# A change to a kernel

A Trainium2 kernel in raw Bass. Each change is traced through the code before it is run; then its result is given, and at the end why.

## The inputs

From the reference program:

~~~python
kernel_name = 'mk_perceiver_d2_seqx_r4_2c8ace'
~~~

The reference program's inputs, by name, type and shape:

~~~text
x: float32 [1, 128, 256]
ctx_768: float32 [1, 12544, 192]
mask_1x1xSxS2_bk0: bool [1, 1, 128, 12544]
L0_xattn_Wq: float32 [256, 256]
L0_xattn_bq: float32 [256]
L0_xattn_Wk: float32 [192, 256]
L0_xattn_bk: float32 [256]
L0_xattn_Wv: float32 [192, 256]
L0_xattn_bv: float32 [256]
L0_xattn_Wo: float32 [256, 256]
L0_xattn_bo: float32 [256]
L0_attn_Wk: float32 [64, 256]
L0_attn_Wv: float32 [64, 256]
L0_attn_Wq: float32 [64, 256]
L0_attn_Wg: float32 [1, 256]
L0_attn_bg: float32 [1]
L0_attn_Wo: float32 [256, 64]
L0_ffn_W1: float32 [1024, 256]
L0_ffn_b1: float32 [1024]
L0_ffn_W2: float32 [256, 1024]
L0_ffn_b2: float32 [256]
L1_xattn_ln_gamma: float32 [256]
L1_xattn_ln_beta: float32 [256]
L1_xattn_Wq: float32 [256, 1024]
L1_xattn_Wkv: float32 [192, 2048]
L1_xattn_Wo: float32 [1024, 256]
L1_xattn_bo: float32 [256]
L1_attn_Wq: float32 [256, 256]
L1_attn_Wk: float32 [256, 256]
L1_attn_Wv: float32 [256, 256]
L1_attn_Wo: float32 [256, 256]
L1_attn_alibi_slopes: float32 [16]
L1_attn_power: float32 [1]
L1_ffn_packed_weight: int32 [16384]
L1_ffn_weight_scale: float32 [1]
L1_ffn_bias: float32 [256]
~~~

## The kernel

This version passes the check below. Parts that the changes do not touch are left out, as marked.

~~~python
from contextlib import ExitStack
import numpy as np
import concourse.bass as bass
from concourse import mybir
F32 = mybir.dt.float32
F32R = mybir.dt.float32r
BF16 = mybir.dt.bfloat16
I32 = mybir.dt.int32
U8 = mybir.dt.uint8
ALU = mybir.AluOpType
ACT = mybir.ActivationFunctionType
AX_X = mybir.AxisListType.X
AX_XY = mybir.AxisListType.XY
P = 128
T = 128
C = 256
CKV = 192
S2 = 12544
H = 16
HQ = H * T
D0 = C // H
D1 = 64
INNER = H * D1
M0 = 64
FF = 4 * C
CH = 896
NCH = S2 // CH
TPC = CH // P
NB = CH // 2
HALVES = 2 * TPC
GROUPS = H // 2
NSUP = NCH // 2
WARM_UP = 14
CLAMP = 10000.0
EPS_LN = 1e-5
BIG = 1.0e30
K_ID, K_TRI, K_ONE, K_DIST, K_SEL, K_HEAD = 0, 128, 256, 384, 512, 640
K_PAR = 648
K_END = 650
R_BV0, R_BO0, R_B2, R_GAM, R_BET, R_BO1, R_FB = range(7)
W_AH, W_AL, W_BH, W_BL = range(4)
X_AH, X_AL, X_B = range(3)
PAIRS = [(W_AH, X_AH), (W_AL, X_AH), (W_AH, X_AL), (W_BH, X_B), (W_BL, X_B)]
KEYS_AT = [0, 1, 2, 3]
VALUES_AT = [4, 5, 6, 7, 8, 9, 10]
K_ORDER = [1 + sorted(KEYS_AT + VALUES_AT).index(u) for u in KEYS_AT]
V_ORDER = [1 + sorted(KEYS_AT + VALUES_AT).index(u) for u in VALUES_AT]
TURNS = ["x0", "o0", "x1", "x2", "x3", "x4", "o4", "x5"]
UNITS = 2 * H
SLOTS = 4
def pair_order(extra):
    order = []
    for h in range(H):
        order += [("above", h), ("base", h)] + extra.get(h, [])
    return order
FULL = pair_order({2: [("keys", 0)], 5: [("keys", 1)], 8: [("diff", 0)], 11: [("diff", 1)]})
LAST = pair_order({1: [("key0", 0)], 4: [("key0", 1)], 7: [("value0", 0)], 9: [("value0", 1)],
                   11: [("value0", 2)], 13: [("value0", 3)]})
def unit_bank(order, kind, i):
    return 2 * (order.index((kind, i)) % 4)
def turn(tag):
    return TURNS.index(tag) + 1
class Signals(dict):
    def __init__(self, nc, ctx):
        super().__init__()
        self.nc, self.ctx = nc, ctx
    def __missing__(self, name):
        self[name] = self.ctx.enter_context(self.nc.semaphore(name))
        return self[name]
def perceiver(nc, a, out):
    with ExitStack() as ctx:
        S = Signals(nc, ctx)
        def sb(name, shape, dt=F32):
            return ctx.enter_context(nc.sbuf_tensor(name, shape, dt))
        ps = ctx.enter_context(nc.psum_tensor("ps", [P, 8, 512], F32))
        raw = sb("raw", [P, 2, CH])
        ct = sb("ct", [P, 2, 3, CH], F32R)
        khl = sb("khl", [P, 2, 2, CH], F32R)
        ks = sb("ks", [P, 2 * GROUPS * CH], F32R)
        ks_v = ks[:, :].rearrange("p (b g n) -> p b g n", b=2, g=GROUPS)
        qs = sb("qs", [P, HQ], F32R)
# ... lines 82 to 91 left out
        wraw = sb("wraw", [P, 2, 2, C])
        k0_at = 2 * GROUPS * CH - HQ - 4 * CH
        qn = ks[:, k0_at:k0_at + HQ].rearrange("p (h q) -> p h q", h=H)
        kn = [ks[:, k0_at + HQ:].rearrange("p (e t n) -> p e t n", e=2, t=2),
              ks[:, 0:4 * CH].rearrange("p (e t n) -> p e t n", e=2, t=2)]
        qp = ks[:, k0_at - 8 * T:k0_at].rearrange("p (l t e q) -> p l t e q", l=2, t=2, e=2)
        qp_raw = v17[:, 1024:1024 + 4 * T].rearrange("p (t e q) -> p t e q", t=2, e=2)
# ... lines 99 to 101 left out
        scrap = v17[:, 0:1024].bitcast(BF16)
        stage = pr_flat[:, 0:SLOTS * CH].rearrange("p (i k n) -> p i k n", i=SLOTS, k=2)
        con = sb("con", [P, K_END])
        rows = sb("rows", [P, 7, C])
# ... lines 106 to 134 left out
        on = sb("on", [P, C])
# ... lines 136 to 150 left out
        negm = khl[:, 1, :, :]
        junk = pr_flat[:, 0:2 * CH].rearrange("p (i j n) -> p i j n", i=2, j=2)
        wv1raw = v17[:, 0:2048].rearrange("p (k n) -> p k n", k=2)
        v1 = v17[:, 0:2048].rearrange("p (b n) -> p b n", b=2)
# ... lines 155 to 157 left out
        wraw_flat = wraw[:, :, :, :].rearrange("p i k n -> p (i k n)")
        mk4 = wraw[:, 0, :, :].rearrange("p k n -> p (k n)")[:, 0:2 * CH // 4].bitcast(I32)
        mq4 = wraw[:, 1, :, :].rearrange("p k n -> p (k n)")[:, 0:2 * CH // 4].bitcast(I32)
        mflat4 = ffw[:, 0:S2 // 4].bitcast(I32)
        mk = mk4.bitcast(U8).rearrange("p (b t q) -> p b t q", b=2, t=TPC)
        mq = mq4.bitcast(U8).rearrange("p (b n) -> p b n", b=2)
        mflat = mflat4.bitcast(U8)
        ident = con[:, K_ID:K_ID + P]
        tri = con[:, K_TRI:K_TRI + P]
        ones = con[:, K_ONE:K_ONE + P]
        dist = con[:, K_DIST:K_DIST + P]
        headsel = con[:, K_HEAD:K_HEAD + 8]
        def bank(b, n=1):
            return ps[:, b:b + n, :].rearrange("p b n -> p (b n)")
        ctx_t = a["ctxT"]
        block = ctx.enter_context(nc.Block())
        @block.sync
        def _(sp):
            def load(dst, src, name):
                sp.dma_start(dst, src).then_inc(S[name], 16)
            def carry_wait():
                sp.sem_inc(S["carried"], 1)
            load(x[:, :], a["x"], "ld_x")
            load(con[:, :], a["constants"], "ld_con")
            load(wq0[:, 0:2, :], a["Wq0"].rearrange("(k p) n -> p k n", k=2), "ld_wq0")
            load(wq0[0:1, 2, :], a["bq0"], "ld_wq0")
            load(wraw[:, 0, :, :], a["Wk0"].rearrange("(k p) n -> p k n", k=2), "ld_wkv0")
            load(wraw[:, 1, :, :], a["Wv0"].rearrange("(k p) n -> p k n", k=2), "ld_wkv0")
            load(bk0[:, :], a["bk0"], "ld_wkv0")
            def load_max0(c, first):
                if not first:
                    sp.wait_ge(S["m0_split"], c)
                load(raw[:, 0, :], ctx_t[0:P, bass.ds(c * CH, CH)], "m0_raw")
                load(raw[0:64, 1, :], ctx_t[P:CKV, bass.ds(c * CH, CH)], "m0_raw")
            load_max0(0, True)
            load(mflat4, a["mask_q"], "ld_mask")
            for r, name in ((R_BV0, "bv0"), (R_BO0, "bo0"), (R_B2, "b2"), (R_GAM, "gamma"),
                            (R_BET, "beta"), (R_BO1, "bo1"), (R_FB, "fbias")):
                load(rows[:, r, :], a[name].partition_broadcast(P).rearrange("p o n -> p (o n)"), "ld_rows")
            load(wo0[:, :, :], a["Wo0"].rearrange("(k p) n -> p k n", k=2), "ld_small")
            load(a0w[:, :, :], a["A0"].rearrange("(k p) n -> p k n", k=2), "ld_small")
            load(a0wo[:, :], a["A0o"], "ld_small")
            load(nbg[:, :], a["bg"].partition_broadcast(P).rearrange("p o n -> p (o n)"), "ld_small")
            load(b1c[:, :], a["b1"], "ld_small")
            load(slp[:, 0:H], a["slopes"].partition_broadcast(P).rearrange("p o n -> p (o n)"), "ld_small")
            load(slp[:, H:H + 1], a["power"].partition_broadcast(P).rearrange("p o n -> p (o n)"), "ld_small")
            load(fsc[:, :], a["fscale"].partition_broadcast(P).rearrange("p o n -> p (o n)"), "ld_small")
            load(pk[:, :, :], a["packed"].rearrange("(k p) n -> p k n", k=2), "ld_small")
            load_max0(1, False)
            sp.wait_ge(S["qp"], 1)
            qs_v = qs[:, :].rearrange("p (t g n) -> p t g n", t=2, g=4)
            for slot, part in ((0, 0), (1, 1), (2, 0)):
                for g in range(4):
                    sp.dma_start(qs_v[32 * slot:32 * slot + 32, :, g, :].bitcast(F32),
                                 qp[32 * g:32 * g + 32, part].rearrange("p t e q -> p t (e q)").bitcast(F32)
                                 ).then_inc(S["qs_rows"], 16)
            load_max0(2, False)
            load_max0(3, False)
            load_max0(4, False)
            load_max0(5, False)
            sp.wait_ge(S["mask_any"], NSUP)
            load(ffw1, a["W1T"].rearrange("(k p) n -> p k n", k=2), "ld_ffw")
            load(ffw2, a["W2T"].rearrange("(k p) n -> p k n", k=8), "ld_ffw")
            with sp.Fori(6, NCH) as c:
                load_max0(c, False)
            def load_sum0(c):
                sp.wait_ge(S["e0_lo"], c + 1)
                load(raw[:, 0, :], ctx_t[0:P, bass.ds(c * CH, CH)], "e0_raw")
                load(raw[0:64, 1, :], ctx_t[P:CKV, bass.ds(c * CH, CH)], "e0_raw")
                load(raw[64:P, 1, :], ctx_t[P:CKV, bass.ds(c * CH, CH)], "e0_raw")
            def stack_keys(c, b):
                sp.wait_ge(S["e0_klo"], 4 * c + 6)
                carry_wait()
                sp.wait_ge(S["e0_score"], HALVES * (c + 1))
                for slot, part in ((0, 0), (1, 0), (2, 1)):
                    for g in range(4):
                        sp.dma_start(ks_v[32 * slot:32 * slot + 32, b, g::4, :].bitcast(F32),
                                     khl[32 * g:32 * g + 32, part, :, :].bitcast(F32)
                                     ).then_inc(S[f"e0_keys{b}"], 16)
            sp.wait_ge(S["m0_split"], NCH)
            load_sum0(0)
            with sp.Fori(0, NCH - 2, 2) as c:
                for b in range(2):
                    load_sum0(c + b + 1)
                    stack_keys(c + b, b)
            load_sum0(NCH - 1)
            stack_keys(NCH - 2, 0)
            stack_keys(NCH - 1, 1)
            sp.wait_ge(S["o0_read"], 1)
            load(wq1, a["Wq1"].rearrange("(k p) n -> p k n", k=2), "ld_w1")
            load(wkt, a["Wkt1"].rearrange("(k p) n -> p k n", k=8), "ld_w1")
            load(wv1raw, a["Wv1"].rearrange("(k p) n -> p k n", k=2), "ld_wv1")
            sp.wait_ge(S["y"], 3)
            load(wo1, a["Wo1"].rearrange("(k p) n -> p k n", k=8), "ld_wo1")
            load(aw, a["A1"].rearrange("(w k p) n -> p w k n", w=4, k=2), "ld_aw")
            sp.wait_ge(S["skips"], 1)
            total = sp.value_load(sup[0:1, 1, NSUP:NSUP + 1], min_val=0, max_val=NSUP)
            with sp.Fori(0, NSUP) as n:
                with sp.If(total - n > 0):
                    s = sp.value_load(sup[0:1, 0, bass.ds(n, 1)], min_val=0, max_val=NSUP - 1)
                    for b in range(2):
                        sp.wait_ge(S["m1_split"], 2 * n + b + 1)
                        load(raw[:, 0, :], ctx_t[0:P, bass.ds((2 * s + b) * CH, CH)], "m1_raw")
                        load(raw[0:64, 1, :], ctx_t[P:CKV, bass.ds((2 * s + b) * CH, CH)], "m1_raw")
                        sp.wait_ge(S["m1_negm"], 2 * n + b + 1)
                        load(mq4[:, b * CH // 4:(b + 1) * CH // 4], a["mask_q"][:, bass.ds((2 * s + b) * (CH // 4), CH // 4)], f"m1_mask{b}")
            sp.wait_ge(S["m1_split"], 2 * total + 1)
            carry_wait()
            with sp.Fori(0, NSUP) as n:
                with sp.If(total - n > 0):
                    s = sp.value_load(sup[0:1, 0, bass.ds(n, 1)], min_val=0, max_val=NSUP - 1)
                    for b in range(2):
                        c = 2 * s + b
                        sp.wait_ge(S["e1_split"], 2 * n + b + 1)
                        load(raw[:, 0, :], ctx_t[0:P, bass.ds(c * CH, CH)], "e1_raw")
                        load(raw[0:64, 1, :], ctx_t[P:CKV, bass.ds(c * CH, CH)], "e1_raw")
                        load(raw[64:P, 1, :], ctx_t[P:CKV, bass.ds(c * CH, CH)], "e1_raw")
                        sp.wait_ge(S["e1_masked"], HALVES * (2 * n + b) + HALVES)
                        carry_wait()
                        load(mk4.rearrange("p (b t q) -> p b t q", b=2, t=TPC)[:, b, :, :], a["mask_k"][bass.ds(c * CH, CH), :]
                             .rearrange("(t p) q -> p t q", p=P), f"e1_mask{b}")
            sp.wait_ge(S["x_done"], 1)
            sp.dma_start(out, x[:, :]).then_inc(S["stored"], 16)
            sp.wait_ge(S["stored"], 16)
        @block.gpsimd
        def _(pool):
            pool.sem_inc(S["e0_lo"], 1)
            pool.sem_inc(S["m1_negm"], 2)
            pool.sem_inc(S["e1_split"], 1)
            def carry_waits(at=2):
                nc.gpsimd.tensor_tensor(pause[:, at:at + 1], pause[:, 1:2], pause[:, 1:2], ALU.add)
            powers = [0]
            def power(x, exponent):
                powers[0] += 1
                pool.wait_ge(S["to_power"], powers[0])
                nc.gpsimd.tensor_tensor(x, x, exponent, ALU.pow).then_inc(S["power"], 1)
            nc.gpsimd.memset(expo[:, 0:1], -0.5).then_inc(S["expo"], 1)
            nc.gpsimd.memset(expo[:, 1:3], 0.5).then_inc(S["expo"], 1)
            nc.gpsimd.memset(pause[:, 1:2], 0.0).then_inc(S["expo"], 1)
            pool.wait_ge(S["expo"], 3)
            power(rstd[:, :], expo[:, 0:1])
            pool.wait_ge(S["power"], 1)
            nc.gpsimd.memset(ks[96:P, 4 * CH:k0_at - 8 * T].bitcast(F32), 1.0).then_inc(S["ks_ones"], 1)
            pool.wait_ge(S["ks_ones"], 1)
            def split_lo0(c, b):
                pool.wait_ge(S["e0_hi"], c + 1)
                pool.wait_ge(S["e0_lo"], c + 1)
                nc.gpsimd.tensor_tensor(ct[:, b, X_AL, :], raw[:, 0, :], ct[:, b, X_AH, :].bitcast(F32),
                                        ALU.subtract).then_inc(S["e0_alo"], 1)
                pool.wait_ge(S["e0_alo"], c + 1)
                nc.gpsimd.tensor_tensor(ct[64:P, b, X_B, :], raw[64:P, 1, :],
                                        ct[64:P, b, X_B, :].bitcast(F32), ALU.subtract
                                        ).then_inc(S["e0_lo"], 1)
            split_lo0(0, 0)
            pool.wait_ge(S["e0_lo"], 2)
            pool.wait_ge(S["m0_head"], UNITS * NSUP)
            nc.gpsimd.memset(ks[96:P, 0:4 * CH].bitcast(F32), 1.0).then_inc(S["ks_ones"], 1)
            pool.wait_ge(S["ks_ones"], 2)
            split_lo0(1, 1)
            pool.wait_ge(S["e0_lo"], 3)
            pool.wait_ge(S["m0_ml"], 1)
            nc.gpsimd.memset(ks[96:P, k0_at - 8 * T:].bitcast(F32), 1.0).then_inc(S["ks_ones"], 1)
            pool.wait_ge(S["ks_ones"], 3)
            with pool.Fori(2, NCH, 2) as c:
                for b in range(2):
                    split_lo0(c + b, b)
            pool.wait_ge(S["thr"], 1)
            pool.wait_ge(S["ld_ffw"], 32)
            pool.wait_ge(S["e0_lo"], NCH + 1)
            for n in range(4):
                w, k = ffw[:, 1024 * n:1024 * n + 1024], n // 2
                nc.gpsimd.tensor_scalar(wraw_flat, w, thr[:, 2 + k:3 + k], None, ALU.is_lt
                                        ).then_inc(S["tern"], 1)
                nc.gpsimd.tensor_scalar(w, w, thr[:, k:k + 1], None, ALU.is_gt).then_inc(S["tern"], 1)
                pool.wait_ge(S["tern"], 3 * n + 2)
                nc.gpsimd.tensor_tensor(w, w, wraw_flat, ALU.subtract).then_inc(S["tern"], 1)
                pool.wait_ge(S["tern"], 3 * n + 3)
            power(rstd[:, :], expo[:, 0:1])
# ... lines 336 to 342 left out
            pool.wait_ge(S["sums_zero"], 1)
            pool.wait_ge(S["e0_proj"], 11 * NCH + 22)
            nc.gpsimd.memset(ct[64:P, :, X_B, :].bitcast(F32), 0.0).then_inc(S["xb_zero"], 1)
            pool.wait_ge(S["xb_zero"], 1)
            pool.wait_ge(S["skips"], 1)
            total = pool.value_load(sup[0:1, 1, NSUP:NSUP + 1], min_val=0, max_val=NSUP)
            with pool.Fori(0, NSUP) as n:
                with pool.If(total - n > 0):
                    for b in range(2):
# ... lines 352 to 358 left out
            carry_waits(3)
            with pool.Fori(0, NSUP) as n:
                with pool.If(total - n > 0):
                    for b in range(2):
# ... lines 363 to 367 left out
                        carry_waits()
                        zeros = lambda rows: pause[0:rows, 1:2].to_broadcast([rows, CH])
                        nc.gpsimd.tensor_tensor(ct[:, b, X_AH, :], raw[:, 0, :], zeros(P), ALU.add
                                                ).then_inc(S["e1_hi"], 1)
                        nc.gpsimd.tensor_tensor(ct[:, b, X_B, :], raw[:, 1, :], zeros(P), ALU.add
                                                ).then_inc(S["e1_hi"], 1)
                        nc.gpsimd.tensor_tensor(x5[0:64, b, :], raw[0:64, 1, :], zeros(64), ALU.add
                                                ).then_inc(S["e1_hi"], 1)
                        pool.wait_ge(S["e1_hi"], 4 * g + 3)
                        nc.gpsimd.tensor_tensor(ct[:, b, X_AL, :], raw[:, 0, :],
                                                ct[:, b, X_AH, :].bitcast(F32), ALU.subtract
                                                ).then_inc(S["e1_hi"], 1)
                        pool.wait_ge(S["e1_hi"], 4 * g + 4)
                        nc.gpsimd.tensor_tensor(ct[64:P, b, X_B, :], raw[64:P, 1, :],
                                                ct[64:P, b, X_B, :].bitcast(F32), ALU.subtract
                                                ).then_inc(S["e1_split"], 1)
            power(rstd[:, :], expo[:, 0:1])
            power(rstd[:, :], expo[:, 0:1])
        @block.scalar
        def _(act):
            act.sem_inc(S["m0_staged"], H)
            act.sem_inc(S["e0_exp"], 2)
            act.sem_inc(S["m1_split"], 1)
            act.sem_inc(S["e1_exp"], 2)
            act.sem_inc(S["e1_v"], 1)
            def transposed(tag, src, dst):
                act.wait_ge(S["turned"], turn(tag))
                nc.scalar.copy(dst, src).then_inc(S["turned_sb"], 1)
            def xnT_copy(tag):
                transposed(tag, ps[:, 0, 0:2 * T], xnT[:, :, :].rearrange("p k t -> p (k t)"))
            act.wait_ge(S["ld_wkv0"], 48)
            for w, i in ((wk0, 0), (wv0, 1)):
                nc.scalar.copy(w[:, W_AH, :], wraw[:, i, 0, :])
                last = nc.scalar.copy(w[:, W_BH, :], wraw[:, i, 1, :])
            last.then_inc(S["w0_hi"], 1)
            xnT_copy("x0")
            def split_max0(c, b):
                act.wait_ge(S["m0_raw"], 32 * (c + 1))
                act.wait_ge(S["m0_proj"], 2 * c + 2)
                nc.scalar.copy(ct[:, b, X_AH, :], raw[:, 0, :])
                nc.scalar.copy(ct[0:64, b, X_B, :], raw[0:64, 1, :]).then_inc(S["m0_split"], 1)
            def base_keys(s, t):
                if t == 0:
                    act.wait_ge(S["m0_head"], UNITS * s)
                act.wait_ge(S["m0_proj"], 4 * s + t + 5)
                at = unit_bank(FULL, "keys", t) if s > 0 else 4 + 2 * t
                nc.scalar.activation(kn[s % 2][:, 0, t, :].rearrange("p (k n) -> p k n", k=2), ps[:, at:at + 2, 0:NB],
                                     ACT.Identity, bias=bk0[:, t:t + 1]).then_inc(S["m0_keys"], 1)
            def split_hi0(c, b):
                act.wait_ge(S["e0_raw"], 48 * (c + 1))
                act.wait_ge(S["e0_proj"], 11 * c + 11)
                nc.scalar.copy(ct[:, b, X_AH, :], raw[:, 0, :])
                nc.scalar.copy(ct[:, b, X_B, :], raw[:, 1, :]).then_inc(S["e0_hi"], 1)
            def above_base(s, h):
                at = unit_bank(FULL if s < NSUP - 1 else LAST, "above", h)
                act.wait_ge(S["m0_head"], UNITS * s + 2 * h + 1 + UNITS)
                act.wait_ge(S["m0_red"], H * s + h - SLOTS + 1 + H)
                nc.scalar.activation(stage[:, h % SLOTS], ps[:, at:at + 2, 0:NB], ACT.Relu
                                     ).then_inc(S["m0_staged"], 1)
            split_max0(0, 0)
            for t in range(2):
                base_keys(0, t)
            split_max0(1, 1)
            split_max0(2, 0)
            split_max0(3, 1)
            for s in range(NSUP - 1):
                for h in range(H):
                    above_base(s, h)
                    if h in (3, 6):
                        base_keys(s + 1, (3, 6).index(h))
                    if h == 8:
                        if s < NSUP - 2:
                            split_max0(2 * s + 4, 0)
                        else:
                            act.wait_ge(S["m0_proj"], 4 * (NSUP - 1) + 6)
                            split_hi0(0, 0)
                    if h == 14 and s < NSUP - 2:
                        split_max0(2 * s + 5, 1)
                if s == 4:
                    act.wait_ge(S["ld_ffw"], 32)
                    for k in range(2):
                        nc.scalar.activation(scrap, ffw[:, 2048 * k:2048 * k + 2048], ACT.Abs,
                                             accum_out=wsum[:, k:k + 1]).then_inc(S["wsum"], 1)
                        act.wait_ge(S["wsum"], k + 1)
            def key_block_hi(c, i, proj, stacked):
                t, n = i // 2, i % 2
                act.wait_ge(S["e0_proj"], proj)
                if stacked is not None and i == 0:
                    act.wait_ge(S[stacked[0]], stacked[1])
                nc.scalar.activation(khl[:, 0, t, n * NB:(n + 1) * NB], ps[:, 5 + i % 2, 0:NB], ACT.Identity,
                                     bias=bk0[:, t:t + 1]).then_inc(S["e0_khi"], 1)
            for h in range(H):
                above_base(NSUP - 1, h)
                if h in (2, 5):
                    t = (2, 5).index(h)
                    at = unit_bank(LAST, "key0", t)
                    act.wait_ge(S["e0_proj"], 22 + 2 * t + 2)
                    nc.scalar.activation(khl[:, 0, t, :].rearrange("p (k n) -> p k n", k=2), ps[:, at:at + 2, 0:NB],
                                         ACT.Identity, bias=bk0[:, t:t + 1]).then_inc(S["e0_khi"], 2)
            act.wait_ge(S["m0_proj"], 4 * NSUP + 4)
            split_hi0(1, 1)
            act.wait_ge(S["m0_row"], 1)
            nc.scalar.copy(qs[96:P, :], bank(0, 4)[96:P, :]).then_inc(S["qs_max"], 1)
            for k in range(2):
                act.wait_ge(S["nm_row"], k + 1)
                nc.scalar.copy(nm[:, 1024 * k:1024 * k + 1024], bank(2 * k, 2)).then_inc(S["nm"], 1)
            def chunk0(c, b, i2, keys, split):
                for u in range(HALVES):
                    g = HALVES * c + u
                    act.wait_ge(S["e0_ok"], g + 1)
                    act.wait_ge(S["e0_pv"], g + 11)
                    nc.scalar.activation(pr[:, (HALVES * b + u) % 4, :], bank(2 * (u % 2), 2), ACT.Exp
                                         ).then_inc(S["e0_exp"], 1)
                    if keys and u - 1 in KEYS_AT:
                        i = KEYS_AT.index(u - 1)
                        key_block_hi(c + 1, i, 22 + 11 * (c + 1) + K_ORDER[i], (f"e0_keys{b}", 192 * (i2 + 1)))
                    if split and u == 9:
                        split_hi0(c + 2, b)
            with act.Fori(0, (NCH - 2) // 2) as i2:
                for b in range(2):
                    chunk0(2 * i2 + b, b, i2, True, True)
            chunk0(NCH - 2, 0, NSUP - 1, True, False)
            chunk0(NCH - 1, 1, NSUP - 1, False, False)
            act.wait_ge(S["e0_pv"], HALVES * NCH + 14)
            nc.scalar.copy(oacc[:, :, :].rearrange("p a q -> p (a q)"), ps[:, 4, :]).then_inc(S["o0_read"], 1)
            def onT_copy(tag):
                transposed(tag, ps[:, 0, 0:2 * T], onT[:, :, :].rearrange("p k t -> p (k t)"))
# ... lines 495 to 499 left out
            nc.scalar.activation(g1[:, 0:1], ps[:, 1, M0:M0 + 1], ACT.Exp, bias=nbg[:, 0:1], scale=-1.0
                                 ).then_inc(S["ga_exp"], 1)
            nc.scalar.copy(on[:, 0:M0], ps[:, 1, 0:M0])
            nc.scalar.copy(onT[0:M0, :, :].rearrange("p k t -> p (k t)"), ps[0:M0, 2, 0:2 * T]
                           ).then_inc(S["ga_kvq"], 1)
            act.wait_ge(S["ga_gate"], 1)
# ... lines 506 to 508 left out
            act.wait_ge(S["ga_reads"], 1)
            nc.scalar.copy(onT[0:M0, 0, :], ps[0:M0, 6, 0:T]).then_inc(S["ga_reads_sb"], 1)
            xnT_copy("x2")
            act.wait_ge(S["ld_wv1"], 16)
            nc.scalar.copy(wv1[:, W_AH, :], wv1raw[:, 0, :])
            nc.scalar.copy(wv1[:, W_BH, :], wv1raw[:, 1, :]).then_inc(S["wv1_hi"], 1)
            xnT_copy("x3")
            for i in range(2):
                act.wait_ge(S["q1_ps"], i + 1)
                nc.scalar.mul(q1[:, 512 * i:512 * i + 512], ps[:, 1 + i, :], D1 ** -0.5).then_inc(S["q1"], 1)
            act.wait_ge(S["qa_ps"], 1)
            nc.scalar.copy(asp[:, 0, :], bank(0, 4)).then_inc(S["qa_hi"], 1)
            act.wait_ge(S["qb_ps"], 1)
            nc.scalar.copy(asp[:, 2, :], bank(4, 4)).then_inc(S["qb_hi"], 1)
            act.wait_ge(S["skips"], 1)
            total = act.value_load(sup[0:1, 1, NSUP:NSUP + 1], min_val=0, max_val=NSUP)
            with act.Fori(0, NSUP) as n:
                with act.If(total - n > 0):
                    for b in range(2):
                        g = 2 * n + b
                        act.wait_ge(S["m1_raw"], 32 * (g + 1))
                        act.wait_ge(S["m1_head"], H * g + H)
                        nc.scalar.copy(ct[:, b, X_AH, :], raw[:, 0, :])
                        nc.scalar.copy(ct[0:64, b, X_B, :], raw[0:64, 1, :]).then_inc(S["m1_split"], 1)
            act.wait_ge(S["m1_row"], 1)
            nc.scalar.copy(asp[64:96, 3, :], bank(0, 4)[64:96, :]).then_inc(S["a5_max"], 1)
            with act.Fori(0, NSUP) as n:
                with act.If(total - n > 0):
                    for b in range(2):
                        g = 2 * n + b
                        for u in range(HALVES):
# ... lines 540 to 545 left out
                            if u % 2 == 0:
                                act.wait_ge(S["e1_vps"], TPC * g + u // 2 + 1)
                                act.wait_ge(S["e1_pv"], k + 2)
                                nc.scalar.copy(v1[:, (TPC * b + u // 2) % 2, :], bank(6, 2)
                                               ).then_inc(S["e1_v"], 1)
            xnT_copy("x4")
            act.wait_ge(S["sa_proj"], 1)
            nc.scalar.copy(onT[:, :, :].rearrange("p k t -> p (k t)"), ps[:, 1, 0:2 * T])
            nc.scalar.copy(v17[:, 0:H * 17].rearrange("p (h d) -> p h d", h=H)[:, :, 0:D0],
                           ps[:, 2, 0:C].rearrange("p (h d) -> p h d", h=H)).then_inc(S["sa_kv"], 1)
            for k in range(2):
# ... lines 557 to 566 left out
        def _(dve):
            V = nc.vector
            steps = [0]
            def link(ins):
                steps[0] += 1
                ins.then_inc(S["dve_step"], 1)
                dve.wait_ge(S["dve_step"], steps[0])
            powers = [0]
            def on_pool(what):
                powers[0] += 1
                dve.sem_inc(S["to_power"], 1)
                dve.wait_ge(S["power"], powers[0])
# ... lines 579 to 587 left out
            def layernorm(tag):
                link(V.bn_stats(st6[:, :], x[:, :]))
                link(V.bn_aggr(mv[:, :], st6[:, :]))
                link(V.tensor_scalar(rstd[:, :], mv[:, 1:2], EPS_LN, None, ALU.add))
                on_pool("rstd")
                steps[0] += 1
                V.tensor_scalar(xn[:, :], x[:, :], mv[:, 0:1], rstd[:, 0:1], ALU.subtract, ALU.mult
                                ).then_inc(S["dve_step"], 1)
                dve.wait_ge(S["dve_step"], steps[0])
            def normed(tag):
                layernorm(tag)
                dve.sem_inc(S["to_turn"], 1)
            def add_to_x(src, row=None):
                if row is not None:
                    link(V.tensor_tensor(x[:, :], x[:, :], rows[:, row, :], ALU.add))
                link(V.tensor_tensor(x[:, :], x[:, :], src, ALU.add))
# ... lines 604 to 633 left out
            def key_differences(s, t, buf, at):
                dve.wait_ge(S["m0_head"], UNITS * s)
                dve.wait_ge(S["m0_keys"], 2 * s + t + 1)
                dve.wait_ge(S["m0_proj"], 4 * s + t + 7)
                V.scalar_tensor_tensor(kn[buf][:, 1, t, :].rearrange("p (k n) -> p k n", k=2), ps[:, at:at + 2, 0:NB],
                                       bk0[:, t:t + 1],
                                       kn[buf][:, 0, t, :].rearrange("p (k n) -> p k n", k=2).bitcast(F32),
                                       ALU.add, ALU.subtract).then_inc(S["m0_diff"], 1)
            def head_max(s, h, order=FULL):
                at = unit_bank(order, "base", h)
                dve.wait_ge(S["m0_head"], UNITS * s + 2 * h + 2 + UNITS)
                dve.wait_ge(S["m0_staged"], H * s + h + 1 + H)
                V.memset(pause2[:, h % 2:h % 2 + 1], 0.0)
                nc.vector.tensor_tensor_reduce(
                    out=stage[:, h % SLOTS], in0=ps[:, at:at + 2, 0:NB], in1=stage[:, h % SLOTS],
                    scale=1.0, scalar=-3.0e38, op0=ALU.add, op1=ALU.max,
                    accum_out=cm[:, h:h + 1]).then_inc(S["m0_red"], 1)
            def merge_max0(s):
                dve.wait_ge(S["m0_red"], H * s + 2 * H)
                V.tensor_tensor(mx[:, :], mx[:, :], cm[:, :], ALU.max).then_inc(S["m0_merge"], 1)
            def any_kept(s):
                if s == 0:
                    dve.wait_ge(S["ld_mask"], 16)
                V.tensor_reduce(cnt[:, s:s + 1], mflat4[:, CH // 2 * s:CH // 2 * (s + 1)], AX_X, ALU.max
                                ).then_inc(S["mask_any"], 1)
            def pair_max0(s, buf, masks=False):
                dve.wait_ge(S["m0_merge"], s + 1)
                for h in range(H):
                    head_max(s, h)
                    if h in (9, 12):
                        t = (9, 12).index(h)
                        key_differences(s + 1, t, 1 - buf, unit_bank(FULL, "diff", t))
                    if masks and 4 <= h < 4 + NSUP:
                        any_kept(h - 4)
                merge_max0(s)
# ... lines 669 to 675 left out
            def key_block_lo(c, i):
                t, n = i // 2, i % 2
                dve.wait_ge(S["e0_khi"], 4 * c + i + 1)
                V.scalar_tensor_tensor(khl[:, 1, t, n * NB:(n + 1) * NB], ps[:, 5 + i % 2, 0:NB],
                                       bk0[:, t:t + 1], khl[:, 0, t, n * NB:(n + 1) * NB].bitcast(F32),
                                       ALU.add, ALU.subtract).then_inc(S["e0_klo"], 1)
# ... lines 682 to 706 left out
            def minus_max(lo_name):
                link(V.tensor_scalar(mx[:, :], mx[:, :], -1.0, None, ALU.mult))
                link(V.tensor_copy(mhi[:, :], mx[:, :]))
                dve.wait_ge(S["ml0"], 1)
                link(V.tensor_copy(ml[:, :, 0], mhi[:, :].bitcast(F32)))
                link(V.tensor_tensor(ml[:, :, 1], mx[:, :], mhi[:, :].bitcast(F32), ALU.subtract))
                dve.sem_inc(S[lo_name], 1)
# ... lines 714 to 726 left out
            def value_tile(c, b, t, proj):
                dve.wait_ge(S["e0_proj"], proj)
                dve.wait_ge(S["e0_pv"], HALVES * c)
                V.tensor_copy(v17_v[:, b, t, :, 0:D0], ps[:, 7, 0:C].rearrange("p (h d) -> p h d", h=H)
                              ).then_inc(S["e0_v"], 1)
# ... lines 732 to 747 left out
            def unpack(s):
                link(V.tensor_scalar(enc[:, :, :], pk[:, :, :], 2 * s, 3, ALU.logical_shift_right,
                                     ALU.bitwise_and))
                link(V.tensor_scalar(wtf[:, :, 64 * s:64 * s + 64], enc[:, :, :], -1.0, fsc[:, 0:1], ALU.add,
                                     ALU.mult))
            def chunk0(c, b, nxt, side=False):
                for u in range(HALVES):
                    k = HALVES * c + u
# ... lines 756 to 852 left out
            total = dve.value_load(sup[0:1, 1, NSUP:NSUP + 1], min_val=0, max_val=NSUP)
            with dve.Fori(0, NSUP) as n:
                with dve.If(total - n > 0):
                    for b in range(2):
# ... lines 857 to 874 left out
            def mask_and_sum(k, b, u):
                sl = pr[:, (HALVES * b + u) % 4, :].rearrange("p (h q) -> p h q", h=8)
                acc = nm[:, 1024 * (u % 2):1024 * (u % 2) + 1024]
                dve.wait_ge(S["e1_exp"], k + 3)
                V.tensor_tensor(sl, sl, mk[:, b, u // 2, :].unsqueeze(1).to_broadcast([P, 8, T]), ALU.mult
                                ).then_inc(S["e1_masked"], 1)
                dve.wait_ge(S["e1_masked"], k + 29)
                dve.wait_ge(S["e1_sum"], k + 4)
                V.tensor_tensor(acc, acc, pr[:, (HALVES * b + u) % 4, :], ALU.add).then_inc(S["e1_sum"], 1)
            dve.wait_ge(S["sums_zero"], 1)
            with dve.Fori(0, NSUP) as n:
                with dve.If(total - n > 0):
                    for b in range(2):
# ... lines 888 to 968 left out
        def _(pe):
            mm = nc.tensor.matmul
            pe.sem_inc(S["m0_proj"], 4)
            pe.sem_inc(S["m0_head"], UNITS)
            pe.sem_inc(S["e0_proj"], 22)
# ... lines 974 to 979 left out
            def transposes(tag, src, b=0):
                pe.wait_ge(S["to_turn"], turn(tag))
                for k in range(2):
                    last = nc.tensor.transpose(ps[:, b, k * T:(k + 1) * T], src[:, k * P:(k + 1) * P], ident)
                last.then_inc(S["turned"], 1)
            def from_xT(dst, xT, w, name):
                for k in range(2):
                    last = mm(dst, xT[:, k, :], w[:, k, :], start=(k == 0), stop=(k == 1))
                last.then_inc(S[name], 1)
# ... lines 989 to 992 left out
            for t in range(2):
                dst = ps[:, 4, t * T:(t + 1) * T]
                for k in range(2):
                    mm(dst, wq0[:, k, t * P:(t + 1) * P], xnT[:, k, :], start=(k == 0), stop=False)
                last = mm(dst, wq0[0:1, 2, t * P:(t + 1) * P], ones[0:1, :], start=False, stop=True)
            last.then_inc(S["qs_ps"], 1)
            def slot_free(order, s, q):
                if s is None or q >= 4:
                    kind, i = order[q - 4]
                    back = 0
                else:
                    kind, i = FULL[len(FULL) + q - 4]
                    back = -1
                if kind == "above":
                    pe.wait_ge(S["m0_staged"], H * (s + back) + i + 1 + H)
                elif kind == "base":
                    pe.wait_ge(S["m0_red"], H * (s + back) + i + 1 + H)
                elif kind == "keys":
                    pe.wait_ge(S["m0_keys"], 2 * (s + 1 + back) + i + 1)
                elif kind == "diff":
                    pe.wait_ge(S["m0_diff"], 2 * (s + 1 + back) + i + 1 + 2)
                elif kind == "key0":
                    pe.wait_ge(S["e0_klo"], 2 * i + 2 + 2)
                elif kind == "value0":
                    pe.wait_ge(S["e0_v"], min(2 * i + 2, TPC) + 1)
            def project_max0(s, e, t, at):
                if t == 0:
                    pe.wait_ge(S["m0_split"], 2 * s + e + 1)
                for n in range(2):
                    dst = ps[:, at + n, 0:NB]
                    mm(dst, wk0[:, W_AH, t * P:(t + 1) * P], ct[:, e, X_AH, n * NB:(n + 1) * NB],
                       start=True, stop=False)
                    last = mm(dst, wk0[0:64, W_BH, t * P:(t + 1) * P], ct[0:64, e, X_B, n * NB:(n + 1) * NB],
                              start=False, stop=True)
                last.then_inc(S["m0_proj"], 1)
            def head_scores(s, buf, kind, h, at):
                t = h // 8
                if h % 8 == 0 and kind == "above":
                    pe.wait_ge(S["m0_keys"], 2 * s + t + 1)
                    pe.wait_ge(S["m0_diff"], 2 * s + t + 3)
                for n in range(2):
                    last = mm(ps[:, at + n, 0:NB], qn[:, h, :],
                              kn[buf][:, 1 if kind == "above" else 0, t, n * NB:(n + 1) * NB],
                              start=True, stop=True)
                last.then_inc(S["m0_head"], 1)
            pe.wait_ge(S["w0_hi"], 1)
            pe.wait_ge(S["qn"], 1)
            for e in range(2):
                for t in range(2):
                    if e == 1:
                        pe.wait_ge(S["m0_keys"], t + 1)
                    project_max0(0, e, t, 4 + 2 * t)
            def pair_max0(s, buf, first=False):
                for q, (kind, i) in enumerate(FULL):
                    if first and q < 4:
                        if q >= 2:
                            pe.wait_ge(S["m0_diff"], q - 2 + 1 + 2)
                    else:
                        slot_free(FULL, s, q)
                    at = unit_bank(FULL, kind, i)
                    if kind in ("above", "base"):
                        head_scores(s, buf, kind, i, at)
                    else:
                        project_max0(s + 1, 0 if kind == "keys" else 1, i, at)
            pair_max0(0, 0, first=True)
            with pe.Fori(1, NSUP - 2, 2) as s:
                for e in range(2):
                    pair_max0(s + e, 1 - e)
            pair_max0(NSUP - 2, 1)
            def project0(c, b, i, at=5, emptied=1):
                t, n = i // 2, i % 2
                if i == 0:
                    pe.wait_ge(S["e0_lo"], c + 2)
                if emptied:
                    pe.wait_ge(S["e0_klo"], 4 * c + i + 1)
                dst = ps[:, at + i % 2, 0:NB]
                for j, (w, xx) in enumerate(PAIRS):
                    last = mm(dst, wk0[:, w, t * P:(t + 1) * P], ct[:, b, xx, n * NB:(n + 1) * NB],
                              start=(j == 0), stop=(j == 4))
                last.then_inc(S["e0_proj"], 1)
            def values0(c, b, t, bank=7, emptied=1):
                if emptied:
                    pe.wait_ge(S["e0_v"], TPC * c + t + emptied)
                for j, (w, xx) in enumerate(PAIRS):
                    last = mm(ps[:, bank, 0:C], ct[:, b, xx, t * P:(t + 1) * P], wv0[:, w, :],
                              start=(j == 0), stop=(j == 4))
                last.then_inc(S["e0_proj"], 1)
            def scores0(c, b, u):
                z, t = u % 2, u // 2
                pe.wait_ge(S["e0_exp"], HALVES * c + u + 1)
                for k in range(4):
                    gg = 4 * z + k
                    last = mm(ps[:, 2 * z + k // 2, (k % 2) * 256:(k % 2) * 256 + 256],
                              ks_v[:, b, gg, t * P:(t + 1) * P], qs[:, gg * 256:gg * 256 + 256],
                              start=True, stop=True)
                last.then_inc(S["e0_score"], 1)
            def weigh0(c, b, u):
                z, t = u % 2, u // 2
                pe.wait_ge(S["e0_exp"], HALVES * c + u + 3)
                pe.wait_ge(S["e0_v"], TPC * c + t + 2)
                for k in range(8):
                    h = 8 * z + k
                    j = h % 4
                    last = mm(ps[32 * j:32 * j + 17, 4, (h // 4) * T:(h // 4 + 1) * T],
                              v17_v[:, b, t, h, :], pr[:, (HALVES * b + u) % 4, k * T:(k + 1) * T],
                              start=False, stop=True, skip_group_check=True)
                last.then_inc(S["e0_pv"], 1)
            pe.wait_ge(S["w0_lo"], 1)
            for q, (kind, i) in enumerate(LAST):
# ... lines 1102 to 1106 left out
                elif kind == "value0":
                    for t in range(2 * i, min(2 * i + 2, TPC)):
                        values0(0, 0, t, bank=at + t % 2, emptied=0)
                else:
                    head_scores(NSUP - 1, 0, kind, i, at)
            pe.wait_ge(S["m0_ml"], 1)
# ... lines 1113 to 1133 left out
            def step0(c, b, u, nxt, last):
                if u + 1 < HALVES:
                    scores0(c, b, u + 1)
                elif not last:
                    scores0(c + 1, 1 - b, 0)
                if nxt and u in KEYS_AT:
                    project0(c + 1, 1 - b, KEYS_AT.index(u))
                if nxt and u in VALUES_AT:
                    values0(c + 1, 1 - b, VALUES_AT.index(u))
                if u > 0:
                    weigh0(c, b, u - 1)
            def round0(c, b, i2, nxt):
                for u in range(1, HALVES - 1):
                    step0(c, b, u, True, False)
                pe.wait_ge(S["ks_ones"], 3)
                pe.wait_ge(S[f"e0_keys{1 - b}"], 192 * (i2 + 1 + b))
                step0(c, b, HALVES - 1, True, False)
                step0(c + 1, 1 - b, 0, nxt, False)
                weigh0(c, b, HALVES - 1)
            pe.wait_ge(S["nm"], 2)
            step0(0, 0, 0, True, False)
            pe.wait_ge(S["zero"], 1)
            pe.wait_ge(S["thr"], 1)
            mm(ps[:, 4, :], zero[:, 0:P], zero[:, :], start=True, stop=True)
            with pe.Fori(0, (NCH - 2) // 2) as i2:
                for b in range(2):
                    round0(2 * i2 + b, b, i2, True)
            round0(NCH - 2, 0, NSUP - 1, False)
            for u in range(1, HALVES):
                step0(NCH - 1, 1, u, False, True)
            weigh0(NCH - 1, 1, HALVES - 1)
            pe.wait_ge(S["o0_read"], 1)
            for k in range(4):
# ... lines 1167 to 1235 left out
            total = pe.value_load(sup[0:1, 1, NSUP:NSUP + 1], min_val=0, max_val=NSUP)
            with pe.Fori(0, NSUP) as n:
                with pe.If(total - n > 0):
                    for b in range(2):
                        g = 2 * n + b
                        pe.wait_ge(S["m1_split"], g + 2)
                        for h in range(H):
                            pe.wait_ge(S["m1_red"], H * g + h + 31)
                            for j in range(2):
                                dst = ps[:, 2 * (h % 2) + j, 0:NB]
                                mm(dst, asp[:, 0, h * T:(h + 1) * T], ct[:, b, X_AH, j * NB:(j + 1) * NB],
                                   start=True, stop=False)
                                last = mm(dst, asp[:, 2, h * T:(h + 1) * T],
# ... lines 1249 to 1257 left out
            def scores1(g, b, u):
                z, t = u % 2, u // 2
                pe.wait_ge(S["e1_exp"], HALVES * g + u + 1)
                passes = [(ct[:, b, X_AH], 0), (ct[:, b, X_AH], 1), (ct[:, b, X_AL], 0), (ct[:, b, X_B], 2)]
                for j in range(2):
                    cols = slice(1024 * z + 512 * j, 1024 * z + 512 * j + 512)
                    for i, (xx, w) in enumerate(passes):
                        mm(ps[:, 2 * z + j, :], xx[:, t * P:(t + 1) * P], asp[:, w, cols],
                           start=(i == 0), stop=False)
                    last = mm(ps[:, 2 * z + j, :], x5[0:96, b, t * P:(t + 1) * P], asp[0:96, 3, cols],
                              start=False, stop=True)
                last.then_inc(S["e1_score"], 1)
            def values1(g, b, t):
                pe.wait_ge(S["e1_v"], TPC * g + t + 1)
                for j in range(2):
                    for i, (w, xx) in enumerate(PAIRS):
                        last = mm(ps[:, 6 + j, :], ct[:, b, xx, t * P:(t + 1) * P],
                                  wv1[:, w, 512 * j:512 * j + 512], start=(i == 0), stop=(i == 4))
                last.then_inc(S["e1_vps"], 1)
# ... lines 1277 to 1350 left out
def kernel(**inputs):
    import concourse.bacc as bacc
    from concourse.bass_utils import run_bass_kernel_spmd
    def at(name):
        return np.asarray(inputs[name])
    def row(v):
        return v.reshape(1, -1)
    def padded(w):
        return np.concatenate([w, w[P:CKV]], axis=0)
# ... lines 1360 to 1397 left out
    a = {k: nc.dram_tensor("in_" + k, v.shape, mybir.dt.from_np(v.dtype), kind="ExternalInput").ap()
         for k, v in feed.items()}
    out = nc.dram_tensor("out", (1, T, C), F32, kind="ExternalOutput").ap()
# ... lines 1401 to 1404 left out
~~~

## The check

Each version is built for the chip and then run in the instruction-level simulator with its race detector on. The run must end, and the outputs must be finite and agree with the reference within bounds. A version can fail by a data race, a semaphore race, a deadlock, NaN or inf, wrong values, a read of memory that it has not written, or a refusal by the build. The simulator fills memory that was never written with NaN and refuses most reads of bytes that still belong to an earlier tile.

## Change 1, to the kernel above

~~~diff
--- before.py
+++ after.py
@@ -184,12 +184,6 @@
             load(wraw[:, 0, :, :], a["Wk0"].rearrange("(k p) n -> p k n", k=2), "ld_wkv0")
             load(wraw[:, 1, :, :], a["Wv0"].rearrange("(k p) n -> p k n", k=2), "ld_wkv0")
             load(bk0[:, :], a["bk0"], "ld_wkv0")
-            def load_max0(c, first):
-                if not first:
-                    sp.wait_ge(S["m0_split"], c)
-                load(raw[:, 0, :], ctx_t[0:P, bass.ds(c * CH, CH)], "m0_raw")
-                load(raw[0:64, 1, :], ctx_t[P:CKV, bass.ds(c * CH, CH)], "m0_raw")
-            load_max0(0, True)
             load(mflat4, a["mask_q"], "ld_mask")
             for r, name in ((R_BV0, "bv0"), (R_BO0, "bo0"), (R_B2, "b2"), (R_GAM, "gamma"),
                             (R_BET, "beta"), (R_BO1, "bo1"), (R_FB, "fbias")):
@@ -203,7 +197,6 @@
             load(slp[:, H:H + 1], a["power"].partition_broadcast(P).rearrange("p o n -> p (o n)"), "ld_small")
             load(fsc[:, :], a["fscale"].partition_broadcast(P).rearrange("p o n -> p (o n)"), "ld_small")
             load(pk[:, :, :], a["packed"].rearrange("(k p) n -> p k n", k=2), "ld_small")
-            load_max0(1, False)
             sp.wait_ge(S["qp"], 1)
             qs_v = qs[:, :].rearrange("p (t g n) -> p t g n", t=2, g=4)
             for slot, part in ((0, 0), (1, 1), (2, 0)):
@@ -211,15 +204,9 @@
                     sp.dma_start(qs_v[32 * slot:32 * slot + 32, :, g, :].bitcast(F32),
                                  qp[32 * g:32 * g + 32, part].rearrange("p t e q -> p t (e q)").bitcast(F32)
                                  ).then_inc(S["qs_rows"], 16)
-            load_max0(2, False)
-            load_max0(3, False)
-            load_max0(4, False)
-            load_max0(5, False)
             sp.wait_ge(S["mask_any"], NSUP)
             load(ffw1, a["W1T"].rearrange("(k p) n -> p k n", k=2), "ld_ffw")
             load(ffw2, a["W2T"].rearrange("(k p) n -> p k n", k=8), "ld_ffw")
-            with sp.Fori(6, NCH) as c:
-                load_max0(c, False)
             def load_sum0(c):
                 sp.wait_ge(S["e0_lo"], c + 1)
                 load(raw[:, 0, :], ctx_t[0:P, bass.ds(c * CH, CH)], "e0_raw")
@@ -234,7 +221,6 @@
                         sp.dma_start(ks_v[32 * slot:32 * slot + 32, b, g::4, :].bitcast(F32),
                                      khl[32 * g:32 * g + 32, part, :, :].bitcast(F32)
                                      ).then_inc(S[f"e0_keys{b}"], 16)
-            sp.wait_ge(S["m0_split"], NCH)
             load_sum0(0)
             with sp.Fori(0, NCH - 2, 2) as c:
                 for b in range(2):
@@ -294,6 +280,13 @@
             nc.gpsimd.memset(expo[:, 0:1], -0.5).then_inc(S["expo"], 1)
             nc.gpsimd.memset(expo[:, 1:3], 0.5).then_inc(S["expo"], 1)
             nc.gpsimd.memset(pause[:, 1:2], 0.0).then_inc(S["expo"], 1)
+            def load_max0(c):
+                if c >= 2:
+                    pool.wait_ge(S["m0_proj"], 2 * c + 2)
+                pool.dma_start(ct[:, c % 2, X_AH, :], ctx_t[0:P, c * CH:(c + 1) * CH]).then_inc(S["m0_ct"], 16)
+                pool.dma_start(ct[0:64, c % 2, X_B, :], ctx_t[P:CKV, c * CH:(c + 1) * CH]).then_inc(S["m0_ct"], 16)
+            load_max0(0)
+            load_max0(1)
             pool.wait_ge(S["expo"], 3)
             power(rstd[:, :], expo[:, 0:1])
             pool.wait_ge(S["power"], 1)
@@ -308,6 +301,8 @@
                 nc.gpsimd.tensor_tensor(ct[64:P, b, X_B, :], raw[64:P, 1, :],
                                         ct[64:P, b, X_B, :].bitcast(F32), ALU.subtract
                                         ).then_inc(S["e0_lo"], 1)
+            for c in range(2, NCH):
+                load_max0(c)
             split_lo0(0, 0)
             pool.wait_ge(S["e0_lo"], 2)
             pool.wait_ge(S["m0_head"], UNITS * NSUP)
@@ -401,11 +396,6 @@
                 last = nc.scalar.copy(w[:, W_BH, :], wraw[:, i, 1, :])
             last.then_inc(S["w0_hi"], 1)
             xnT_copy("x0")
-            def split_max0(c, b):
-                act.wait_ge(S["m0_raw"], 32 * (c + 1))
-                act.wait_ge(S["m0_proj"], 2 * c + 2)
-                nc.scalar.copy(ct[:, b, X_AH, :], raw[:, 0, :])
-                nc.scalar.copy(ct[0:64, b, X_B, :], raw[0:64, 1, :]).then_inc(S["m0_split"], 1)
             def base_keys(s, t):
                 if t == 0:
                     act.wait_ge(S["m0_head"], UNITS * s)
@@ -424,25 +414,16 @@
                 act.wait_ge(S["m0_red"], H * s + h - SLOTS + 1 + H)
                 nc.scalar.activation(stage[:, h % SLOTS], ps[:, at:at + 2, 0:NB], ACT.Relu
                                      ).then_inc(S["m0_staged"], 1)
-            split_max0(0, 0)
             for t in range(2):
                 base_keys(0, t)
-            split_max0(1, 1)
-            split_max0(2, 0)
-            split_max0(3, 1)
             for s in range(NSUP - 1):
                 for h in range(H):
                     above_base(s, h)
                     if h in (3, 6):
                         base_keys(s + 1, (3, 6).index(h))
-                    if h == 8:
-                        if s < NSUP - 2:
-                            split_max0(2 * s + 4, 0)
-                        else:
-                            act.wait_ge(S["m0_proj"], 4 * (NSUP - 1) + 6)
-                            split_hi0(0, 0)
-                    if h == 14 and s < NSUP - 2:
-                        split_max0(2 * s + 5, 1)
+                    if h == 8 and s == NSUP - 2:
+                        act.wait_ge(S["m0_proj"], 4 * (NSUP - 1) + 6)
+                        split_hi0(0, 0)
                 if s == 4:
                     act.wait_ge(S["ld_ffw"], 32)
                     for k in range(2):
@@ -1017,7 +998,7 @@
                     pe.wait_ge(S["e0_v"], min(2 * i + 2, TPC) + 1)
             def project_max0(s, e, t, at):
                 if t == 0:
-                    pe.wait_ge(S["m0_split"], 2 * s + e + 1)
+                    pe.wait_ge(S["m0_ct"], 32 * (2 * s + e + 1))
                 for n in range(2):
                     dst = ps[:, at + n, 0:NB]
                     mm(dst, wk0[:, W_AH, t * P:(t + 1) * P], ct[:, e, X_AH, n * NB:(n + 1) * NB],
~~~

### Trace

1. Hunks, in order.
   - Sync: `load_max0` goes, with its writes of `raw`, its `m0_raw` increments and its `m0_split` waits.
   - Sync: the calls for chunks 1, 2 to 5 and 6 to 13 go, as does `sp.wait_ge(S["m0_split"], NCH)` before `load_sum0(0)`.
   - Pool: a new `load_max0(c)` issues two DMAs straight into `ct[:, c % 2, X_AH, :]` and `ct[0:64, c % 2, X_B, :]`. Each adds 16 to `m0_ct`. Chunks 0 and 1 are issued early.
   - Pool: chunks 2 to 13 are issued before `split_lo0(0, 0)`.
   - Scalar: `split_max0` and all its calls go; the `split_hi0(0, 0)` call stays under `h == 8 and s == NSUP - 2`.
   - Tensor: `project_max0` waits on `m0_ct` at `32 * (2 * s + e + 1)`.

2. Operand legality of the new DMAs. `ct` is `F32R` and, by the `bitcast(F32)` on other float32r DMAs, `ctx_t` is taken as float32. A float32r destination is a cast, and the Trainium skill (DMA: Bandwidth & Descriptors) allows a cast only on DMAs issued from GpSimd. These are `pool.dma_start`, so the queue is the legal one. Shapes: [128, 896] from rows 0 to 127, and [64, 896] from rows 128 to 191; columns end at 14 * 896 = 12544 = `S2`. Both lie in bounds.

3. Does reuse of a `ct` half wait for its readers? The wait is `m0_proj >= 2 * c + 2` for c >= 2. Tensor starts the semaphore at 4, and each chunk adds 2, one per t. For c = 2 the bound is 6, which is 4 plus both projections of chunk 0. For c = 3 it is 8, after chunk 1. For c = 8 it is 18 = 4 + 14, after chunks 0 to 6. For c = 13 it is 28 = 4 + 24, after chunks 0 to 11. In `FULL` the order is keys 0, keys 1, diff 0, diff 1, so chunks are projected in rising order. The write-after-read is closed by `pool.wait_ge(S["m0_proj"], 2 * c + 2)`.

4. Can Pool now block a producer it needs? Before the loop over 2 to 13, Pool does the expo memsets, the first `power` and the `ks_ones` memset. The `power` serves the first layernorm. Inside the loop it waits only for projections. Projection of chunk 2 happens in `pair_max0(0, ...)`, which needs chunks 0 and 1, the keys from Scalar and the head reductions. None of the printed lines there waits on a later Pool instruction. The next Pool step, `split_lo0(0, 0)`, waits on `e0_hi`, produced after `m0_proj >= 30`. The last load needs only 28. No cycle appears in the printed lines.

5. Removed waits on Sync. `load_sum0(0)` now waits only on `e0_lo >= 1`, which `pool.sem_inc(S["e0_lo"], 1)` meets at the start. Is `raw` still in use by the first pass? Its readers there were `split_max0`, now gone, so nothing else printed touches `raw` before. `load_sum0(1)` still waits for `e0_lo >= 2`, after both subtractions of chunk 0. That suspicion closes. `mask_any` still guards the overwrite of `ffw`.

6. Removed Scalar blocks. `split_hi0(0, 0)` writes `ct` half 0 after `m0_proj >= 4 * 6 + 6 = 30`, which is 4 + 26, so chunks 0 to 12 are projected. The last even chunk is 12. `split_hi0(1, 1)` stands behind `m0_proj >= 32`, all fourteen chunks. Tensor passed `m0_ct` for each chunk before projecting, so a sound `m0_ct` wait would also order the DMA writes before these copies. `base_keys` keeps its own `m0_proj` wait. These close on condition that the `m0_ct` wait is sound.

7. What does the wait on `m0_ct` prove? For chunk 0, Tensor waits for 32. Chunk 0 issues two DMAs, 16 each. Pool then issues chunk 1 at once: `if c >= 2` skips any wait for c = 1. Four DMAs are thus in flight, all raising `m0_ct`, with a possible total of 64.

8. Can increments of chunk 1 help meet 32? The Trainium skill says a DMA runs on up to 16 engines that finish independently, and that two DMAs in flight sharing one semaphore let a wait for an earlier one pass on early completions of the later one. It asks for one semaphore per in-flight slot. The same queue orders starts, not completions. So 32 can be reached, for example, by 16 from the first DMA of chunk 0, some from its second and the remainder from chunk 1, while part of `ct[0:64, 0, X_B, :]` has not landed. Nothing between the two calls separates them.

9. Did the earlier form have this? There `load_max0(1, False)` waited for `m0_split >= 1`, and that increment came after `act.wait_ge(S["m0_raw"], 32)`. So all 32 of chunk 0 arrived before chunk 1 was issued, and the shared semaphore was sound. Likewise `e0_keys{b}`, `m1_mask{b}` and `e1_mask{b}` use one name per half. The lost split step was what serialised the counts.

10. Does it recur? Chunk 2 is issued at `m0_proj >= 6`, chunk 3 at 8. The 8 comes from chunk 1's projections, which say nothing about chunk 2 having landed. Tensor waits for 96 before reading chunk 2, with chunk 3 possibly in flight toward 128. A middle pair, chunks 8 and 9, is the same: 288 for chunk 8, with chunk 9 released by `m0_proj >= 20`, after chunk 7. At the end, chunk 12 waits for 416 while chunk 13 can be adding toward 448. Chunk c + 2 cannot overlap chunk c, since its issue follows that chunk's projection; only neighbouring chunks mix.

11. Could a final total save it? Only the wait for 448 is an exact total of everything issued. The first wait, 32, already has rival increments, independent of the left-out lines, since both issuing calls and the wait are printed.

12. Weighing. Legality, bounds, reuse of `ct`, reuse of `raw` and progress all close on printed lines. The remaining fault is the shared `m0_ct` count with two chunks in flight, met at Tensor's first `project_max0`. Its data consequence is a possible early read of `ct`, but the ambiguous wait comes first, and a detector would report it as a wait that different increments can meet. Values might well agree if the simulated DMAs complete in issue order, so a pass remains possible if the detector accepts that order. The forecast is a semaphore race on `m0_ct`.

Verdict before the run: it fails with a semaphore race (chance of passing: 17 in 100).

### Result

The version failed with a semaphore race.

~~~text
SemaphoreRace: PE (I-4424) waits for semaphore $138 m0_ct >= 32, which can be met by Pool (I-395) (incremented it to 16), Pool (I-396) (incremented it to 32) and also by Pool (I-397) (incremented it to 48), Pool (I-398) (incremented it to 64): on hardware the wait may pass after either.
~~~

## Trying a fix

Steps 7, 8 and 10 found this fault. I-395 and I-396 are chunk 0's two Pool loads, I-397 and I-398 chunk 1's, which lift `m0_ct` to 64 beside the PE wait for 32. Each half of `ct` needs its own count.

~~~diff
--- before.py
+++ after.py
@@ -284,6 +284,6 @@
                 if c >= 2:
                     pool.wait_ge(S["m0_proj"], 2 * c + 2)
-                pool.dma_start(ct[:, c % 2, X_AH, :], ctx_t[0:P, c * CH:(c + 1) * CH]).then_inc(S["m0_ct"], 16)
-                pool.dma_start(ct[0:64, c % 2, X_B, :], ctx_t[P:CKV, c * CH:(c + 1) * CH]).then_inc(S["m0_ct"], 16)
+                pool.dma_start(ct[:, c % 2, X_AH, :], ctx_t[0:P, c * CH:(c + 1) * CH]).then_inc(S[f"m0_ct{c % 2}"], 16)
+                pool.dma_start(ct[0:64, c % 2, X_B, :], ctx_t[P:CKV, c * CH:(c + 1) * CH]).then_inc(S[f"m0_ct{c % 2}"], 16)
             load_max0(0)
             load_max0(1)
@@ -999,5 +999,5 @@
             def project_max0(s, e, t, at):
                 if t == 0:
-                    pe.wait_ge(S["m0_ct"], 32 * (2 * s + e + 1))
+                    pe.wait_ge(S[f"m0_ct{e}"], 32 * (s + 1))
                 for n in range(2):
                     dst = ps[:, at + n, 0:NB]
~~~

Chunk 2 * s + e is load s + 1 of half e, so the bound is 32 * (s + 1), ending at 224. The next load into that half waits on `m0_proj` until this chunk is projected, hence after the Tensor wait. Two names replace the removed `m0_raw` and `m0_split`, so semaphores should suffice. A fault hidden behind the first, such as a left-out user of a removed semaphore, remains possible; a pass is likely. Chance of passing: 82 in 100.

The patched version passed the check.

The patched version passed, though it was not run on a chip. The patch cures the fault: each wait on a half's name now needs every increment issued on it so far. Both chunks may still be in flight together, and the direct loads from Pool stay, so nothing of the change is given up. The pass also bears on the doubt about left-out users of `m0_raw` and `m0_split`: none stopped the run.

## Why change 1 failed

Where a wait counts the increments of DMAs in flight, an increment that it does not count is safe only when it is ordered after the wait or after the increments that the wait counts. Neither held for neighbouring chunks here. Before the change, the `m0_split` wait in Sync's `load_max0` supplied that order.

A chip could give wrong values: the Trainium skill (DMA: Bandwidth & Descriptors) reports stale data on trn2 from such a wait, and Tensor could read part of `ct` half 0 early. That was not run.

The trace in hindsight. The trace's forecast was right, and steps 7 and 8 decided it. The condition left in step 6, that the `m0_ct` wait be sound, is met by the per-half semaphores. The patched version keeps the casting Pool DMAs, the removal of the `m0_split` waits and the position of the loop, so its pass settles for this check the doubts of steps 2, 4, 5 and 6. Step 4 rested on printed lines only, with some Tensor and Vector lines left out. The last sentence of step 10 claims too much: the increments of chunk c + 2 do come after the wait for chunk c, but when that wait passes early the projection does not prove that chunk c has landed, so the two loads could still overlap in one half of `ct`.

To carry over. When a change drops the stage that serialised loads into two buffer halves, check whether loads of both halves can now be in flight on one semaphore while a wait counts the increments of only one of them.
